# A change to a kernel

A Trainium2 kernel in raw Bass. Each change is traced through the code before it is run; then its result is given, and at the end why.

## The inputs

From the reference program:

~~~python
kernel_name = 'mk_cond_resid_d4_seqx_r8_8c8696'
~~~

The reference program's inputs, by name, type and shape:

~~~text
x: float32 [8, 256, 128]
cond_8: float32 [8, 8]
L0_cond_weight: float32 [8, 128, 128]
L0_cond_mask: float32 [128, 128]
L0_cond_bias: float32 [128]
L1_cond_W_base: float32 [128, 128]
L1_cond_b_base: float32 [128]
L1_cond_As: float32 [8, 16, 128]
L1_cond_Bs: float32 [8, 128, 16]
L2_cond_skill_gate: float32 [8, 128, 512]
L2_cond_skill_up: float32 [8, 128, 512]
L2_cond_skill_down: float32 [8, 512, 128]
L2_cond_shared_gate: float32 [128, 512]
L2_cond_shared_up: float32 [128, 512]
L2_cond_shared_down: float32 [512, 128]
L3_cond_W_up: float32 [8, 256, 128]
L3_cond_b_up: float32 [8, 256]
L3_cond_W_gate: float32 [8, 256, 128]
L3_cond_b_gate: float32 [8, 256]
L3_cond_W_down: float32 [8, 128, 256]
L3_cond_b_down: float32 [8, 128]
~~~

## The kernel

This version passes the check below. Parts that the changes do not touch are left out, as marked.

~~~python
from contextlib import ExitStack
import numpy as np
import concourse.bass as bass
from concourse import mybir
F32 = mybir.dt.float32
F32R = mybir.dt.float32r
I32 = mybir.dt.int32
ALU = mybir.AluOpType
ACT = mybir.ActivationFunctionType
AX_X = mybir.AxisListType.X
P = 128
B, S, D = 8, 256, 128
E = 8
RANK = 16
LORA_SCALE = 32.0 / RANK
I_MOE = 512
H_L3 = 256
TOKENS = B * S
PAIR = 2 * S
PAIRS = B // 2
SLAB = 3 * 256
SLAB_GU = 512
WIDE = 2 * SLAB_GU + 256
RAW_AT = SLAB_GU
DOWN_AT = 2 * SLAB_GU
HALVES = I_MOE // 256
SLABS_EXPERTS = E * HALVES
SLABS_L3 = E
MOE_LAYER_SCALE = 1.0 / 12
TBLK = D // RANK
UNITS_SHARED = PAIRS * 4
UNITS_ROUTED = B * 4
PREPS = UNITS_ROUTED + B
R0 = UNITS_SHARED
T0 = UNITS_SHARED + UNITS_ROUTED
W_SLOTS = 4
H_SLOTS = 4
DOWN_LAG = 3
ACC_AT = 2
ACC_BIAS = 2
WARM_UP = 3
HI_UNIT = {2: 0, 3: 1, 5: 2, 6: 3, 8: 4, 9: 5, 10: 6, 11: 7}
X2_AFTER_UNIT = {0: 1, 3: 2, 5: 3}
HI_L3_Q = {2 * e + 2: e for e in range(E)}
LO_L3_Q = {4 * k + 5: k for k in range(E // 2)}
BIAS_POOL_Q = 1
BIAS_DVE_Q = 8
POOL_SUMS = range(2, 4)
OUT_GROUPS = ((0, 1), (1, 2), (2, 3), (4, 5), (3, 4), (5, 6), (6, 7), (7, 8))
DMA = 16
C_COND = 0
C_ROW = C_COND + B * E
C_DIAG = C_ROW + B
C_RANK = C_DIAG + B * RANK
C_VECS = C_RANK + E
C_W = C_VECS + 2 + 5 * E
C_COLS = C_W + 4 * P
def build(nc, x_first, first_in, second_in, third_in, x_rest, slabs_moe, slabs_l3, slabs_shared, outT):
    with ExitStack() as ctx:
        def sb(name, shape, dt=F32):
            return ctx.enter_context(nc.sbuf_tensor(name, shape, dt))
        def bank(name):
            return ctx.enter_context(nc.psum_tensor(name, [P, 512], F32))
        def sem(name):
            return ctx.enter_context(nc.semaphore(name))
# ... lines 66 to 68 left out
        taken = [0]
        def early(*shape):
            n = int(np.prod(shape))
            at = taken[0]
            taken[0] += n
            part = scratch[:, at:at + n]
            return part if len(shape) == 1 else part.rearrange("p (a b) -> p a b", b=shape[1])
        x_res = sb("x_res", [P, TOKENS])
        cond_all = sb("cond_all", [P, C_COLS])
        second_sb = early(6, P)
        third_sb = early(4, P)
        zeros = early(S)
        cond_sb = cond_all[:, C_COND:C_ROW].rearrange("p (b e) -> p b e", e=E)
        cond_row = cond_all[:, C_ROW:C_DIAG]
        y_diag = cond_all[:, C_DIAG:C_RANK]
        rank_e = cond_all[:, C_RANK:C_VECS]
        lora_bT, mask = second_sb[:, 4, :], second_sb[:, 5, :]
        lora_a, w_baseT, ident, lora_aT = (third_sb[:, k, :] for k in range(4))
        w_l0_parts = [cond_all[:, C_W:C_COLS].rearrange("p (k o) -> p k o", o=P), second_sb[:, 0:4, :]]
        bias_l0, bias_l1 = cond_all[:, C_VECS:C_VECS + 1], cond_all[:, C_VECS + 1:C_VECS + 2]
        bias_l3 = cond_all[:, C_VECS + 2:C_W].rearrange("p (k e) -> p k e", e=E)
        cond_scaled = sb("cond_scaled", [P, B])
        lora_bw = early(B, P)
        base_i = early(P)
        a_bias_y = sb("a_bias_y", [P, B])
        w0_b = early(B, P)
        r1_b = early(B, P)
        m_b = early(B, P)
        c_b = sb("c_b", [P, B])
# ... lines 98 to 129 left out
        gate_ps = [bank("gate0"), bank("gate1")]
        up_ps = [bank("up0"), bank("up1"), bank("up2"), bank("up3")]
        acc_ps = ctx.enter_context(nc.psum_tensor("acc", [P, 2 * 512], F32))
        l3_up = [up_ps[0], up_ps[1], up_ps[3]]
        last_gate = [gate_ps[1][:, 0:S], gate_ps[0][:, 0:S]]
        last_up = [up_ps[1][:, 0:S], up_ps[3][:, 0:S]]
        m_banks = [gate_ps[0][:, 0:S], gate_ps[1][:, 0:S], up_ps[1][:, 0:S], acc_ps[:, S:2 * S]]
        d_first, d_second, d_third, d_x, d_x_rest = (
            sem(n) for n in ("d_first", "d_second", "d_third", "d_x", "d_x_rest"))
        d_expert = [sem(f"d_expert{e}") for e in range(E)]
        d_l3 = [sem(f"d_l3_{k}") for k in range(E // 2)]
        d_gu = [sem(f"d_gu{k}") for k in range(W_SLOTS)]
        moe_hi, moe_lo = sem("moe_hi"), sem("moe_lo")
        l3_hi, l3_lo = sem("l3_hi"), sem("l3_lo")
        d_shared = [sem("d_shared0"), sem("d_shared1")]
# ... lines 145 to 150 left out
            sem(n) for n in ("top1_ready", "top2_ready", "second_ready", "hit_ready", "key_ready", "first_ready"))
        sum_ready, total_ready, scale_ready, route_ready = (
            sem(n) for n in ("sum_ready", "total_ready", "scale_ready", "route_ready"))
        w0_sum, lora_sum = sem("w0_sum"), sem("lora_sum")
        w0_ready, r1_ready = sem("w0_ready"), sem("r1_ready")
        m_sum, m_ready = sem("m_sum"), sem("m_ready")
        a_bias_sum, a_bias_ready, c_sum = sem("a_bias_sum"), sem("a_bias_ready"), sem("c_sum")
        x2_first_sum, x2_sum, x2_ready, x2_hi_half, x2_hi, x2_lo = (
            sem(n) for n in ("x2_first_sum", "x2_sum", "x2_ready", "x2_hi_half", "x2_hi", "x2_lo"))
        shift_ready, exp_ready, table_ready = sem("shift_ready"), sem("exp_ready"), sem("table_ready")
        sh_hi_ready, sh_lo_ready = sem("sh_hi_ready"), sem("sh_lo_ready")
        gate_ready, up_ready = sem("gate_ready"), sem("up_ready")
        act_done, prod_done = sem("act_done"), sem("prod_done")
        h_hi_done, h_lo_done = sem("h_hi_done"), sem("h_lo_done")
        down_done = sem("down_done")
        acc_read = sem("acc_read")
# ... lines 167 to 170 left out
        def acc(group, n):
            return acc_ps[:, bass.ds((group % 2) * 512, n)]
        def l3_acc(t):
            return (acc(0, S), acc(1, S), up_ps[2][:, 0:S])[t % 3]
        def slab_of(engine, q):
            return engine.value_load(slab_at[0:1, bass.ds(q, 1)], min_val=0,
                                     max_val=(SLABS_EXPERTS + SLABS_L3 - 1) * WIDE)
        def slab_cols(at, offset, n):
            return slabs_flat[:, bass.ds(at + offset, n)]
        def hi_part(first, n):
            return slabs[:, first:first + n, 0:SLAB_GU]
        def raw_part(first, n):
            return slabs[:, first:first + n, RAW_AT:RAW_AT + SLAB_GU]
        def x2_ps(b):
            if b < 2:
                return up_ps[2 + b][:, 0:S]
            return acc_ps[:, 512 + (b % 2) * S:512 + (b % 2 + 1) * S]
        def h_of(u):
            return up_ps[u % 4][:] if u < T0 else l3_up[(u - T0) % 3][:]
        def rows(ap, b):
            return ap.unsqueeze(1).to_broadcast([P, b, ap.shape[-1]])
        slabs_flat = slabs[:].rearrange("p s w -> p (s w)")
        @block.sync
        def _(sp):
            sp.dma_start(cond_all[:, :], first_in).then_inc(d_first, DMA)
            sp.dma_start(second_sb[:, :, :], second_in).then_inc(d_second, DMA)
            sp.dma_start(third_sb[:, :, :], third_in).then_inc(d_third, DMA)
            sp.dma_start(x_res[:, 0:PAIR], x_first).then_inc(d_x, DMA)
            sp.dma_start(sh_raw[:, 0:SLAB], slabs_shared[0]).then_inc(d_shared[0], DMA)
            sp.dma_start(sh_raw[:, SLAB:], slabs_shared[1]).then_inc(d_shared[1], DMA)
            sp.dma_start(x_res[:, PAIR:], x_rest).then_inc(d_x_rest, DMA)
            for e in range(E):
                sp.dma_start(slabs[:, 2 * e:2 * e + 2, RAW_AT:], slabs_moe[:, 2 * e:2 * e + 2, :]).then_inc(d_expert[e], DMA)
            for k in range(E // 2):
                if k == 1:
                    sp.wait_ge(x2_sum, PAIRS - 1)
                first = SLABS_EXPERTS + 2 * k
                sp.dma_start(slabs[:, first:first + 2, RAW_AT:], slabs_l3[:, 2 * k:2 * k + 2, :]).then_inc(d_l3[k], DMA)
            sp.wait_ge(table_ready, 1)
            sp.wait_ge(moe_lo, E)
            for q in range(PREPS):
                if q == UNITS_ROUTED:
                    sp.wait_ge(l3_lo, E // 2)
                if q >= W_SLOTS:
                    sp.wait_ge(up_ready, R0 + q - W_SLOTS + 1)
                at = slab_of(sp, q)
                sp.dma_start(w_gu[:, q % W_SLOTS, :].bitcast(F32),
                             slab_cols(at, 0, 2 * SLAB_GU)).then_inc(d_gu[q % W_SLOTS], DMA)
            for first_b, after_b in OUT_GROUPS:
                last_b = after_b - 1
                if last_b in POOL_SUMS:
                    sp.wait_ge(summed, last_b - POOL_SUMS[0] + 1)
                else:
                    sp.wait_ge(acc_read, ACC_BIAS + PAIRS + B + last_b + 1)
                at = slice(first_b * S, after_b * S)
                sp.dma_start(outT[:, at], x_res[:, at]).then_inc(d_out, DMA)
            sp.wait_ge(d_out, len(OUT_GROUPS) * DMA)
        @block.tensor
        def _(pe):
            def mm(out, lhsT, rhs, start, stop):
                return nc.tensor.matmul(out, lhsT, rhs, start=start, stop=stop)
            def split_product(out, a_hi, a_lo, b_hi, b_lo, start=True, stop=True):
                mm(out, a_hi, b_hi, start, False)
                mm(out, a_hi, b_lo, False, False)
                return mm(out, a_lo, b_hi, False, stop)
            pe.wait_ge(zeros_ready, 1)
            for _ in range(WARM_UP):
                mm(acc_ps[:, 0:S], zeros[:, 0:P], zeros[:], True, True)
            for k in range(2):
                pe.wait_ge((d_first, d_second)[k], DMA)
                for i in range(4):
                    last = mm(up_ps[2 + k][:, i * P:(i + 1) * P], w_l0_parts[k][:, i, :], y_diag, True, True)
                last.then_inc(w0_sum, 1)
            pe.wait_ge(d_third, DMA)
            def lora(out, first_b, n):
                mm(out, lora_a, lora_bw[:, first_b:first_b + n, :].rearrange("p b o -> p (b o)"),
                   True, True).then_inc(lora_sum, 1)
            pe.wait_ge(bw_ready, 1)
            lora(gate_ps[0][:, 0:S], 0, 2)
            mm(acc_ps[:, 512:512 + B], lora_aT, bias_l0.to_broadcast([P, B]), True, True).then_inc(a_bias_sum, 1)
            pe.wait_ge(bw_ready, 2)
            lora(gate_ps[1][:], 2, 4)
            def matrix(p):
                pe.wait_ge(r1_ready, (1, 3, 3, 3)[p])
                pe.wait_ge(w0_ready, 2)
                if p == 3:
                    pe.wait_ge(acc_read, ACC_BIAS)
                for b in (2 * p, 2 * p + 1):
                    at = (b % 2) * P
                    last = mm(m_banks[p][:, at:at + P], w0_b[:, b, :], r1_b[:, b, :], True, True)
                last.then_inc(m_sum, 1)
            matrix(0)
            pe.wait_ge(bw_ready, 3)
            lora(up_ps[1][:, 0:S], 6, 2)
            pe.wait_ge(base_ready, 1)
            pe.wait_ge(a_bias_ready, 1)
            mm(acc_ps[:, 0:B], base_i[:], bias_l0.to_broadcast([P, B]), True, False)
            mm(acc_ps[:, 0:B], lora_bT, a_bias_y[:], False, True).then_inc(c_sum, 1)
            pe.wait_ge(d_x, DMA)
            def first_x2():
                pe.wait_ge(m_ready, 1)
                for b in range(2):
                    mm(x2_ps(b), m_b[:, b, :], x_res[:, b * S:(b + 1) * S], True, True).then_inc(x2_first_sum, 1)
            def x2(p):
                pe.wait_ge(m_ready, p + 1)
                pe.wait_ge(d_x_rest, DMA)
                if p == 1:
                    pe.wait_ge(a_bias_ready, 1)
                else:
                    pe.wait_ge(x2_ready, p)
                    pe.wait_ge(x2_lo, p)
                for k in range(2):
                    b = 2 * p + k
                    last = mm(x2_ps(b), m_b[:, b, :],
                              x_res[:, b * S:(b + 1) * S], True, True)
                last.then_inc(x2_sum, 1)
            def gate_free(u):
                if u >= 2:
                    pe.wait_ge(act_done, u - 1 if u <= T0 + 1 else T0 + 2 * (u - 1 - T0))
            def up_free(u):
                if u in (2, 3):
                    pe.wait_ge(x2_ready, 1)
                    pe.wait_ge(x2_lo, 1)
                elif u >= T0:
                    pe.wait_ge(h_lo_done, (T0 - 3, T0 - 2, T0)[u - T0] if u < T0 + 3 else u - 2)
                elif u >= 4:
                    pe.wait_ge(h_lo_done, u - 3)
            def up_bank(u):
                return up_ps[u % 4] if u < T0 else l3_up[(u - T0) % 3]
            def shared_up(p, c):
                u = 4 * p + c
                gate_free(u)
                up_free(u)
                at = (c // 2) * SLAB + (c % 2) * P
                tok = bass.ds(p * PAIR, PAIR)
                for out, off, done in ((gate_ps[c % 2], 0, gate_ready), (up_ps[c], 256, up_ready)):
                    w = slice(at + off, at + off + P)
                    split_product(out[:], sh_hi[:, w], sh_lo[:, w], x_hi[:, tok], x_lo[:, tok]).then_inc(done, 1)
            def first_shared_up():
                pe.wait_ge(x2_hi_half, 1)
                pe.wait_ge(x2_hi, 1)
                parts = ((gate_ps[0], slice(0, P), gate_ready), (up_ps[0], slice(256, 256 + P), up_ready))
                for out, w, _ in parts:
                    mm(out[:], sh_hi[:, w], x_hi[:, 0:PAIR], True, False)
                pe.wait_ge(sh_lo_ready, 1)
                for out, w, _ in parts:
                    mm(out[:], sh_lo[:, w], x_hi[:, 0:PAIR], False, False)
                pe.wait_ge(x2_lo, 1)
                for out, w, done in parts:
                    mm(out[:], sh_hi[:, w], x_lo[:, 0:PAIR], False, True).then_inc(done, 1)
            def hidden_split(u):
                pe.wait_ge(h_hi_done, u + 1)
                pe.wait_ge(h_lo_done, u + 1)
            def acc_bank_free(group):
                pe.wait_ge(acc_read, group + 1)
            def shared_down(p, c):
                u = 4 * p + c
                hidden_split(u)
                if c == 0:
                    acc_bank_free(p)
                if u == 0:
                    pe.wait_ge(m_ready, PAIRS)
                if u == 4:
                    pe.wait_ge(x2_ready, PAIRS)
                    pe.wait_ge(x2_lo, PAIRS)
                at = (c // 2) * SLAB + SLAB_GU + (c % 2) * P
                w = slice(at, at + P)
                split_product(acc(p, 512), sh_hi[:, w], sh_lo[:, w], h_hi[:, c, :], h_lo[:, c, :],
                              c == 0, c == 3).then_inc(down_done, 1)
            def weights_here(q):
                pe.wait_ge(d_gu[q % W_SLOTS], (q // W_SLOTS + 1) * DMA)
            def gate_up_split(q, off):
                slot = q % W_SLOTS
                return (w_gu[:, slot, off:off + P], w_gu[:, slot, SLAB_GU + off:SLAB_GU + off + P])
            def slab_up(u, q, b):
                gate_free(u)
                up_free(u)
                weights_here(q)
                tok = slice(b * S, (b + 1) * S)
                for out, off, done in ((gate_ps[u % 2], 0, gate_ready), (up_bank(u), 256, up_ready)):
                    for c in range(2):
                        w_hi, w_lo = gate_up_split(q, off + c * P)
                        last = split_product(out[:, c * S:(c + 1) * S], w_hi, w_lo, x_hi[:, tok], x_lo[:, tok])
                    last.then_inc(done, 1)
            def slab_down(u, q, out, start, stop):
                hidden_split(u)
                pe.wait_ge(wd_hi_done, q + 1)
                pe.wait_ge(wd_lo_done, q + 1)
                for c in range(2):
                    w = slice(c * P, (c + 1) * P)
                    h = slice(c * S, (c + 1) * S)
                    last = split_product(out, dn_hi[:, q % W_SLOTS, w], dn_lo[:, q % W_SLOTS, w],
                                         h_hi[:, u % H_SLOTS, h], h_lo[:, u % H_SLOTS, h],
                                         start and c == 0, stop and c == 1)
                last.then_inc(down_done, 1)
            def routed_down(q):
                b, j = q // 4, q % 4
                if j == 0:
                    acc_bank_free(PAIRS + b)
                slab_down(R0 + q, q, acc(b, S), j == 0, j == 3)
# ... lines 371 to 376 left out
            x2(X2_AFTER_UNIT[0])
            for u in range(1, UNITS_SHARED):
                p, c = u // 4, u % 4
                if p == 0:
                    pe.wait_ge(sh_hi_ready, c // 2 + 1)
                    pe.wait_ge(sh_lo_ready, c // 2 + 1)
                    pe.wait_ge(m_ready, 3)
                if c == 0:
                    pe.wait_ge(x2_hi, p + 1)
                    pe.wait_ge(x2_lo, p + 1)
                shared_up(p, c)
                if u >= DOWN_LAG:
                    shared_down((u - DOWN_LAG) // 4, (u - DOWN_LAG) % 4)
# ... lines 390 to 397 left out
            def l3_down(t):
                if t < 2:
                    acc_bank_free(PAIRS + B + t)
                elif t == 2:
                    pe.wait_ge(h_lo_done, T0 - 1)
                elif t >= 3:
                    pe.wait_ge(acc_read, ACC_BIAS + PAIRS + B + t - 2)
                slab_down(T0 + t, UNITS_ROUTED + t, l3_acc(t), True, True)
            def last_gate_up():
# ... lines 407 to 419 left out
            def last_down():
# ... lines 421 to 424 left out
                for c in range(2):
# ... lines 426 to 429 left out
                    last = split_product(l3_acc(t), dn_hi[:, t % 4, w], dn_lo[:, t % 4, w],
                                         h_hi[:, t % 4, h], h_lo[:, t % 4, h], c == 0, c == 1)
                last.then_inc(down_done, 1)
            for t in range(B):
                pe.wait_ge(x3_hi, t + 1)
# ... lines 435 to 447 left out
        def _(act):
            act.wait_ge(shift_ready, 1)
            nc.scalar.activation(expd[:], shifted[:], ACT.Exp).then_inc(exp_ready, 1)
            act.wait_ge(d_second, DMA)
            act.wait_ge(scaled_ready, 1)
            for group in ((0, 1), (2, 3, 4, 5), (6, 7)):
                for b in group:
                    last = nc.scalar.activation(lora_bw[:, b], lora_bT, ACT.Identity, scale=cond_scaled[:, b:b + 1])
                last.then_inc(bw_ready, 1)
            def round_shared(k):
                act.wait_ge(d_shared[k], DMA)
                at = slice(k * SLAB, (k + 1) * SLAB)
                nc.scalar.activation(sh_hi[:, at], sh_raw[:, at], ACT.Copy).then_inc(sh_hi_ready, 1)
            def round_x2(p):
                act.wait_ge(x2_sum, p)
                for b in (2 * p, 2 * p + 1):
                    last = nc.scalar.activation(x_hi[:, b * S:(b + 1) * S], x2_ps(b), ACT.Identity, bias=c_b[:, b:b + 1])
                last.then_inc(x2_hi, 1)
            round_shared(0)
            act.wait_ge(top2_ready, 1)
            act.wait_ge(zeros_ready, 2)
            nc.scalar.activation(exp_pick[:], shift_pick[:], ACT.Exp).then_inc(second_ready, 1)
            nc.scalar.activation(table_first[:, 0:1], cond_sb[:, 0, 0:1], ACT.Gelu_apprx_tanh)
            act.wait_ge(x2_first_sum, 1)
            act.wait_ge(acc_read, ACC_BIAS)
            nc.scalar.activation(x_hi[:, 0:S], x2_ps(0), ACT.Identity, bias=c_b[:, 0:1]).then_inc(x2_hi_half, 1)
            round_shared(1)
            def gelu(u):
                act.wait_ge(gate_ready, u + 1)
                if u >= 2:
                    act.wait_ge(prod_done, u - 1)
                nc.scalar.activation(h_act[:, u % 2, :], gate_ps[u % 2][:], ACT.Gelu_apprx_tanh).then_inc(act_done, 1)
            def round_h(u):
                act.wait_ge(prod_done, u + 1)
                if u >= H_SLOTS:
                    act.wait_ge(down_done, u + 1 - H_SLOTS)
                nc.scalar.activation(h_hi[:, u % H_SLOTS, :], h_of(u), ACT.Copy).then_inc(h_hi_done, 1)
            def round_expert(e):
                act.wait_ge(d_expert[e], DMA)
                nc.scalar.activation(hi_part(2 * e, 2).bitcast(F32R), raw_part(2 * e, 2), ACT.Copy).then_inc(moe_hi, 1)
            def round_l3(e):
                act.wait_ge(d_l3[e // 2], DMA)
                first = SLABS_EXPERTS + e
                nc.scalar.activation(hi_part(first, 1).bitcast(F32R), raw_part(first, 1), ACT.Copy).then_inc(l3_hi, 1)
            def round_down(q):
                at = slab_of(act, q)
                if q >= W_SLOTS:
                    act.wait_ge(down_done, R0 + q - W_SLOTS + 1)
                nc.scalar.activation(dn_hi[:, q % W_SLOTS, :], slab_cols(at, DOWN_AT, 256),
                                     ACT.Copy).then_inc(wd_hi_done, 1)
# ... lines 498 to 512 left out
            def add_bias(t):
                act.wait_ge(down_done, T0 + t + 1)
                act.wait_ge(acc_read, ACC_BIAS + PAIRS + B + t)
                nc.scalar.activation(out_part[:, t - POOL_SUMS[0], :], l3_acc(t), ACT.Identity,
                                     bias=bias_b[:, 4, t:t + 1]).then_inc(acc_read, 1)
# ... lines 518 to 546 left out
        def _(pool):
            steps = [0]
            def then(ins):
                steps[0] += 1
                ins.then_inc(pool_step, 1)
                pool.wait_ge(pool_step, steps[0])
            def over_e(ap):
                return ap.unsqueeze(2).to_broadcast([P, B, E])
            def lo_shared(k):
                at = slice(k * SLAB, (k + 1) * SLAB)
                pool.wait_ge(d_shared[k], DMA)
                pool.wait_ge(sh_hi_ready, k + 1)
                nc.gpsimd.tensor_tensor(sh_lo[:, at], sh_raw[:, at],
                                        sh_hi[:, at].bitcast(F32), ALU.subtract).then_inc(sh_lo_ready, 1)
            pool.wait_ge(top1_ready, 1)
            nc.gpsimd.tensor_tensor(shifted[:], cond_sb, over_e(top1[:]), ALU.subtract).then_inc(shift_ready, 1)
            pool.wait_ge(d_third, DMA)
            nc.gpsimd.tensor_tensor(base_i[:], ident, w_baseT, ALU.add).then_inc(base_ready, 1)
            pool.wait_ge(hit_ready, 1)
            nc.gpsimd.tensor_tensor(key[:], hit[:, 1], rows(rank_e, B), ALU.mult).then_inc(key_ready, 1)
            lo_shared(0)
            pool.wait_ge(first_ready, 1)
            table = slab_at[0:1, 0:UNITS_ROUTED].rearrange("p (b k h) -> p k b h", k=2, h=HALVES)
            for k in range(2):
# ... lines 571 to 573 left out
            nc.gpsimd.tensor_scalar(slab_at[0:1, UNITS_ROUTED:], first[0:1, 0], -float(WIDE),
                                    float((SLABS_EXPERTS + E) * WIDE), ALU.mult, ALU.add).then_inc(table_ready, 1)
            lo_shared(1)
            pool.wait_ge(second_ready, 1)
            pool.wait_ge(sum_ready, 1)
            then(nc.gpsimd.tensor_tensor(w_pick[:], exp_pick[:], rows(exp_sum[:], 2), ALU.mult))
            nc.gpsimd.tensor_tensor(w_sum[:], w_pick[:, 0], w_pick[:, 1], ALU.add).then_inc(total_ready, 1)
            pool.wait_ge(scale_ready, 1)
            then(nc.gpsimd.tensor_tensor(w_norm[:], w_pick[:], rows(w_sum[:], 2), ALU.mult))
            nc.gpsimd.tensor_scalar(w_part[:], w_norm[:], 1.0 - MOE_LAYER_SCALE, None, ALU.mult)
            then(nc.gpsimd.tensor_scalar(w_rest[:], w_norm[:], MOE_LAYER_SCALE, None, ALU.mult))
            nc.gpsimd.tensor_tensor(w_route[:].rearrange("p (b k) -> p k b", k=2), w_rest[:], w_part[:],
                                    ALU.add).then_inc(route_ready, 1)
            for e in range(E):
                pool.wait_ge(moe_hi, e + 1)
                nc.gpsimd.tensor_tensor(raw_part(2 * e, 2).bitcast(F32R), raw_part(2 * e, 2), hi_part(2 * e, 2),
                                        ALU.subtract).then_inc(moe_lo, 1)
            def lo_down(q):
                at = slab_of(pool, q)
                pool.wait_ge(wd_hi_done, q + 1)
                nc.gpsimd.tensor_tensor(dn_lo[:, q % W_SLOTS, :], slab_cols(at, DOWN_AT, 256),
                                        dn_hi[:, q % W_SLOTS, :].bitcast(F32), ALU.subtract).then_inc(wd_lo_done, 1)
            def lo_x3(b):
                pool.wait_ge(x3_hi, b + 1)
                at = slice(b * S, (b + 1) * S)
                nc.gpsimd.tensor_tensor(x_lo[:, at], x_res[:, at], x_hi[:, at].bitcast(F32),
                                        ALU.subtract).then_inc(x3_lo, 1)
            def lo_l3(k):
                pool.wait_ge(l3_hi, 2 * k + 2)
                first = SLABS_EXPERTS + 2 * k
                nc.gpsimd.tensor_tensor(raw_part(first, 2).bitcast(F32R), raw_part(first, 2), hi_part(first, 2),
                                        ALU.subtract).then_inc(l3_lo, 1)
# ... lines 606 to 616 left out
            def add_residual(t):
                pool.wait_ge(acc_read, ACC_BIAS + PAIRS + B + t + 1)
                at = slice(t * S, (t + 1) * S)
                nc.gpsimd.tensor_tensor(x_res[:, at], out_part[:, t - POOL_SUMS[0], :], x_res[:, at],
                                        ALU.add).then_inc(summed, 1)
            for q in range(UNITS_ROUTED, PREPS):
                if q == PREPS - 1:
# ... lines 624 to 629 left out
        def _(dve):
            V = nc.vector
            steps = [0]
            def then(ins):
                steps[0] += 1
                ins.then_inc(dve_step, 1)
                dve.wait_ge(dve_step, steps[0])
            def over_e(ap):
                return ap.unsqueeze(2).to_broadcast([P, B, E])
            def choose_biases():
                then(V.tensor_reduce(bias_b[:], bias_prod[:], AX_X, ALU.add))
            V.memset(zeros[:], 0.0).then_inc(zeros_ready, 1)
            V.memset(shift_pick[:, 0], 0.0).then_inc(zeros_ready, 1)
            dve.wait_ge(d_first, DMA)
            V.tensor_scalar(cond_scaled[:], cond_row, LORA_SCALE, None, ALU.mult).then_inc(scaled_ready, 1)
            V.tensor_reduce(top1[:], cond_sb, AX_X, ALU.max).then_inc(top1_ready, 1)
            dve.wait_ge(top1_ready, 1)
            then(V.tensor_tensor(hit[:, 0], cond_sb, over_e(top1[:]), ALU.is_equal))
            then(V.tensor_tensor(key[:], hit[:, 0], rows(rank_e, B), ALU.mult))
            then(V.tensor_reduce(first[:, 0], key[:], AX_X, ALU.max))
            then(V.tensor_tensor(one_hot[:], rows(rank_e, B), over_e(first[:, 0]), ALU.is_equal))
            dve.wait_ge(d_second, DMA)
            def mask_w0(k):
                dve.wait_ge(w0_sum, k + 1)
                kk = slice(4 * k, 4 * k + 4)
                V.tensor_tensor(
                    w0_b[:].rearrange("o b (k t) -> o k b t", t=RANK)[:, kk],
                    up_ps[2 + k][:].rearrange("o (k b t) -> o k b t", k=4, t=RANK),
                    mask.rearrange("o (k t) -> o k t", t=RANK)[:, kk].unsqueeze(2).to_broadcast([P, 4, B, RANK]),
                    ALU.mult).then_inc(w0_ready, 1)
            mask_w0(0)
            dve.wait_ge(shift_ready, 1)
            then(V.scalar_tensor_tensor(rest[:], one_hot[:], -3.0e38, shifted[:], ALU.mult, ALU.add))
            V.tensor_reduce(shift_pick[:, 1], rest[:], AX_X, ALU.max).then_inc(top2_ready, 1)
            dve.wait_ge(top2_ready, 1)
            V.tensor_tensor(hit[:, 1], rest[:], over_e(shift_pick[:, 1]), ALU.is_equal).then_inc(hit_ready, 1)
            mask_w0(1)
            dve.wait_ge(base_ready, 1)
            def add_base(k, first_b, n, bank):
                dve.wait_ge(lora_sum, k + 1)
                V.tensor_tensor(r1_b[:, first_b:first_b + n, :], bank.rearrange("c (b o) -> c b o", b=n),
                                rows(base_i[:], n), ALU.add).then_inc(r1_ready, 1)
            def combine(k):
                dve.wait_ge(m_sum, k + 1)
                bb = slice(2 * k, 2 * k + 2)
                V.tensor_tensor(m_b[:, bb, :], m_banks[k].rearrange("c (b o) -> c b o", b=2),
                                r1_b[:, bb, :], ALU.add).then_inc(m_ready, 1)
            add_base(0, 0, 2, gate_ps[0][:, 0:S])
            dve.wait_ge(a_bias_sum, 1)
            V.tensor_tensor(a_bias_y[:], acc_ps[:, 512:512 + B], cond_scaled[:], ALU.mult).then_inc(a_bias_ready, 1)
            add_base(1, 2, 4, gate_ps[1][:])
            dve.wait_ge(r1_ready, 1)
            combine(0)
            add_base(2, 6, 2, up_ps[1][:, 0:S])
            dve.wait_ge(key_ready, 1)
            V.tensor_reduce(first[:, 1], key[:], AX_X, ALU.max).then_inc(first_ready, 1)
            dve.wait_ge(c_sum, 1)
            V.tensor_scalar(c_b[:], acc_ps[:, 0:B], bias_l1, None, ALU.add).then_inc(acc_read, ACC_BIAS)
            dve.wait_ge(acc_read, ACC_BIAS)
            dve.wait_ge(x2_first_sum, 2)
            V.tensor_scalar(x_hi[:, S:2 * S], x2_ps(1), c_b[:, 1:2], None, ALU.add).then_inc(x2_hi, 1)
            def split_x2(p):
                dve.wait_ge(x2_hi, p + 1)
                for b in (2 * p, 2 * p + 1):
                    at = slice(b * S, (b + 1) * S)
                    last = V.scalar_tensor_tensor(x_lo[:, at], x2_ps(b), c_b[:, b:b + 1], x_hi[:, at].bitcast(F32),
                                                  ALU.add, ALU.subtract)
                last.then_inc(x2_lo, 1)
            def keep_x2(p):
                for b in (2 * p, 2 * p + 1):
                    at = slice(b * S, (b + 1) * S)
                    last = V.tensor_scalar(x_res[:, at], x2_ps(b), c_b[:, b:b + 1], None, ALU.add)
                last.then_inc(x2_ready, 1)
            dve.wait_ge(x2_hi_half, 1)
            split_x2(0)
            dve.wait_ge(r1_ready, 3)
            combine(1)
            combine(2)
            keep_x2(0)
            def lo_h(u):
                dve.wait_ge(h_hi_done, u + 1)
                V.tensor_tensor(h_lo[:, u % H_SLOTS, :], h_of(u),
                                h_hi[:, u % H_SLOTS, :].bitcast(F32), ALU.subtract).then_inc(h_lo_done, 1)
            def product(u, weight=None):
                k = u % 2
                dve.wait_ge(act_done, u + 1)
                dve.wait_ge(up_ready, u + 1)
                if weight is None:
                    ins = V.tensor_tensor(h_of(u), h_act[:, k, :], h_of(u), ALU.mult)
                else:
                    ins = V.scalar_tensor_tensor(h_of(u), h_act[:, k, :], weight, h_of(u), ALU.mult, ALU.mult)
                ins.then_inc(prod_done, 1)
            def add_acc(group, n, down):
                at = slice(group * n, (group + 1) * n)
                dve.wait_ge(down_done, down)
                V.tensor_tensor(x_res[:, at], acc(group, n), x_res[:, at], ALU.add).then_inc(acc_read, 1)
            def round_x3(b):
                dve.wait_ge(acc_read, ACC_BIAS + PAIRS + b + 1)
                at = slice(b * S, (b + 1) * S)
                V.tensor_copy(x_hi[:, at], x_res[:, at]).then_inc(x3_hi, 1)
            def weigh():
                dve.wait_ge(exp_ready, 1)
                then(V.tensor_reduce(exp_sum[:], expd[:], AX_X, ALU.add))
                V.reciprocal(exp_sum[:], exp_sum[:]).then_inc(sum_ready, 1)
            def normalise():
                dve.wait_ge(total_ready, 1)
                V.reciprocal(w_sum[:], w_sum[:]).then_inc(scale_ready, 1)
# ... lines 737 to 767 left out
            def finish(t):
                dve.wait_ge(down_done, T0 + t + 1)
                at = slice(t * S, (t + 1) * S)
                V.scalar_tensor_tensor(x_res[:, at], l3_acc(t), bias_b[:, 4, t:t + 1], x_res[:, at],
                                       ALU.add, ALU.add).then_inc(acc_read, 1)
# ... lines 773 to 790 left out
            for c in range(2):
# ... lines 792 to 794 left out
                V.scalar_tensor_tensor(last_up[c], last_up[c], bias_b[:, 2 + c, t:t + 1],
                                       h_act[:, t % 2, at], ALU.add, ALU.mult).then_inc(prod_done, 1)
                if c == 0:
                    lo_h(u - 1)
            dve.wait_ge(acc_read, ACC_BIAS + PAIRS + B + 4)
            finish(4)
            for c in range(2):
# ... lines 802 to 807 left out
def cond_layout(cond, vecs, w_l0):
    p = np.arange(P)
    c = np.zeros((P, C_COLS), np.float32)
    c[:, C_COND:C_ROW] = cond.reshape(1, B * E)
    c[:, C_ROW:C_DIAG] = cond.T[p // RANK]
    diag = c[:, C_DIAG:C_RANK].reshape(P, B, RANK)
    diag[p, :, p % RANK] = cond.T[p // RANK]
    c[:, C_DIAG:C_RANK] = diag.reshape(P, B * RANK)
    c[:, C_RANK:C_VECS] = E - np.arange(E)
    c[:, C_VECS:C_W] = vecs
    c[:, C_W:] = w_l0.reshape(P, 4 * P)
    return c
def kernel(x, cond_8, L0_cond_weight, L0_cond_mask, L0_cond_bias, L1_cond_W_base, L1_cond_b_base,
           L1_cond_As, L1_cond_Bs, L2_cond_skill_gate, L2_cond_skill_up, L2_cond_skill_down,
           L2_cond_shared_gate, L2_cond_shared_up, L2_cond_shared_down, L3_cond_W_up, L3_cond_b_up,
           L3_cond_W_gate, L3_cond_b_gate, L3_cond_W_down, L3_cond_b_down):
    import concourse.bacc as bacc
    from concourse.bass_utils import run_bass_kernel_spmd
    a = np.asarray
    cat = np.concatenate
    def moe_slabs(gate, up, down):
        n = gate.shape[0]
        cols = [w.reshape(n, D, HALVES, 256).transpose(1, 0, 2, 3) for w in (gate, up)]
        rows = down.reshape(n, HALVES, 2, P, D).transpose(3, 0, 1, 2, 4).reshape(P, n, HALVES, 2 * D)
        return cat([*cols, rows], axis=3).reshape(P, n * HALVES, SLAB)
    up3, gate3 = (a(w).transpose(2, 0, 1) for w in (L3_cond_W_up, L3_cond_W_gate))
    down3 = a(L3_cond_W_down).transpose(2, 0, 1).reshape(2, P, E, D).transpose(1, 2, 0, 3).reshape(P, E, 2 * D)
    slabs_moe = moe_slabs(a(L2_cond_skill_gate), a(L2_cond_skill_up), a(L2_cond_skill_down))
    slabs_l3 = cat([up3, gate3, down3], axis=2)
    slabs_shared = moe_slabs(a(L2_cond_shared_gate)[None], a(L2_cond_shared_up)[None],
                             a(L2_cond_shared_down)[None]).reshape(P, HALVES * SLAB)
    w_l0 = a(L0_cond_weight).reshape(E, D, TBLK, RANK).transpose(0, 3, 2, 1).reshape(P, TBLK, D)
    second = cat([w_l0[:, 4:], a(L1_cond_Bs).transpose(0, 2, 1).reshape(P, 1, D), a(L0_cond_mask)[:, None]], axis=1)
    third = np.stack([a(L1_cond_As).reshape(P, D), a(L1_cond_W_base).T, np.eye(P, dtype=np.float32),
                      a(L1_cond_As).reshape(P, D).T], axis=1)
    chunks = [a(v).reshape(E, 2, P).transpose(2, 1, 0).reshape(P, 2 * E) for v in (L3_cond_b_up, L3_cond_b_gate)]
    vecs = cat([a(L0_cond_bias)[:, None], a(L1_cond_b_base)[:, None], *chunks, a(L3_cond_b_down).T], axis=1)
    xT = a(x).transpose(2, 0, 1).reshape(P, TOKENS)
    data = {
        "x_first": xT[:, 0:PAIR], "x_rest": xT[:, PAIR:], "first_in": cond_layout(a(cond_8), vecs, w_l0[:, 0:4]),
        "second_in": second, "third_in": third,
        "slabs_moe": slabs_moe, "slabs_l3": slabs_l3, "slabs_shared": slabs_shared.reshape(P, HALVES, SLAB).transpose(1, 0, 2),
    }
    data = {k: np.ascontiguousarray(v) for k, v in data.items()}
    nc = bacc.Bacc("TRN2", target_bir_lowering=False, num_devices=1, dynamic_dma_scratch_size=1024)
    args = {k: nc.dram_tensor(k, v.shape, F32, kind="ExternalInput").ap() for k, v in data.items()}
    outT = nc.dram_tensor("outT", (P, TOKENS), F32, kind="ExternalOutput").ap()
    build(nc, outT=outT, **args)
    r = run_bass_kernel_spmd(nc, [data], core_ids=[0])
    got = r.results[0]["outT"]
    return np.ascontiguousarray(got.reshape(P, B, S).transpose(1, 2, 0))
~~~

## The check

Each version is built for the chip and then run in the instruction-level simulator with its race detector on. The run must end, and the outputs must be finite and agree with the reference within bounds. A version can fail by a data race, a semaphore race, a deadlock, NaN or inf, wrong values, a read of memory that it has not written, or a refusal by the build. The simulator fills memory that was never written with NaN and refuses most reads of bytes that still belong to an earlier tile.

## Change 1, to the kernel above

~~~diff
--- before.py
+++ after.py
@@ -38,7 +38,7 @@
 DOWN_LAG = 3
 ACC_AT = 2
 ACC_BIAS = 2
-WARM_UP = 3
+WARM_UP = (256, 256, 128)
 HI_UNIT = {2: 0, 3: 1, 5: 2, 6: 3, 8: 4, 9: 5, 10: 6, 11: 7}
 X2_AFTER_UNIT = {0: 1, 3: 2, 5: 3}
 HI_L3_Q = {2 * e + 2: e for e in range(E)}
@@ -54,8 +54,8 @@
 C_RANK = C_DIAG + B * RANK
 C_VECS = C_RANK + E
 C_W = C_VECS + 2 + 5 * E
-C_COLS = C_W + 4 * P
-def build(nc, x_first, first_in, second_in, third_in, x_rest, slabs_moe, slabs_l3, slabs_shared, outT):
+C_COLS = C_W + 2 * P
+def build(nc, x_first, first_in, second_in, third_in, fourth_in, x_rest, slabs_moe, slabs_l3, slabs_shared, outT):
     with ExitStack() as ctx:
         def sb(name, shape, dt=F32):
             return ctx.enter_context(nc.sbuf_tensor(name, shape, dt))
@@ -75,16 +75,19 @@
             return part if len(shape) == 1 else part.rearrange("p (a b) -> p a b", b=shape[1])
         x_res = sb("x_res", [P, TOKENS])
         cond_all = sb("cond_all", [P, C_COLS])
-        second_sb = early(6, P)
+        second_sb = early(5, P)
         third_sb = early(4, P)
-        zeros = early(S)
+        fourth_sb = early(3, P)
+        zeros = early(P)
         cond_sb = cond_all[:, C_COND:C_ROW].rearrange("p (b e) -> p b e", e=E)
         cond_row = cond_all[:, C_ROW:C_DIAG]
         y_diag = cond_all[:, C_DIAG:C_RANK]
         rank_e = cond_all[:, C_RANK:C_VECS]
-        lora_bT, mask = second_sb[:, 4, :], second_sb[:, 5, :]
-        lora_a, w_baseT, ident, lora_aT = (third_sb[:, k, :] for k in range(4))
-        w_l0_parts = [cond_all[:, C_W:C_COLS].rearrange("p (k o) -> p k o", o=P), second_sb[:, 0:4, :]]
+        lora_bT, mask, lora_a = second_sb[:, 4, :], third_sb[:, 2, :], third_sb[:, 3, :]
+        w_baseT, ident, lora_aT = (fourth_sb[:, k, :] for k in range(3))
+        w_l0_blocks = [cond_all[:, C_W + k * P:C_W + (k + 1) * P] for k in range(2)]
+        w_l0_blocks += [second_sb[:, k, :] for k in range(4)]
+        w_l0_blocks += [third_sb[:, k, :] for k in range(2)]
         bias_l0, bias_l1 = cond_all[:, C_VECS:C_VECS + 1], cond_all[:, C_VECS + 1:C_VECS + 2]
         bias_l3 = cond_all[:, C_VECS + 2:C_W].rearrange("p (k e) -> p k e", e=E)
         cond_scaled = sb("cond_scaled", [P, B])
@@ -134,8 +137,8 @@
         last_gate = [gate_ps[1][:, 0:S], gate_ps[0][:, 0:S]]
         last_up = [up_ps[1][:, 0:S], up_ps[3][:, 0:S]]
         m_banks = [gate_ps[0][:, 0:S], gate_ps[1][:, 0:S], up_ps[1][:, 0:S], acc_ps[:, S:2 * S]]
-        d_first, d_second, d_third, d_x, d_x_rest = (
-            sem(n) for n in ("d_first", "d_second", "d_third", "d_x", "d_x_rest"))
+        d_first, d_second, d_third, d_fourth, d_x, d_x_rest = (
+            sem(n) for n in ("d_first", "d_second", "d_third", "d_fourth", "d_x", "d_x_rest"))
         d_expert = [sem(f"d_expert{e}") for e in range(E)]
         d_l3 = [sem(f"d_l3_{k}") for k in range(E // 2)]
         d_gu = [sem(f"d_gu{k}") for k in range(W_SLOTS)]
@@ -154,6 +157,7 @@
         w0_sum, lora_sum = sem("w0_sum"), sem("lora_sum")
         w0_ready, r1_ready = sem("w0_ready"), sem("r1_ready")
         m_sum, m_ready = sem("m_sum"), sem("m_ready")
+        r1_first, m_first_sum, m_first = sem("r1_first"), sem("m_first_sum"), sem("m_first")
         a_bias_sum, a_bias_ready, c_sum = sem("a_bias_sum"), sem("a_bias_ready"), sem("c_sum")
         x2_first_sum, x2_sum, x2_ready, x2_hi_half, x2_hi, x2_lo = (
             sem(n) for n in ("x2_first_sum", "x2_sum", "x2_ready", "x2_hi_half", "x2_hi", "x2_lo"))
@@ -195,6 +199,7 @@
             sp.dma_start(cond_all[:, :], first_in).then_inc(d_first, DMA)
             sp.dma_start(second_sb[:, :, :], second_in).then_inc(d_second, DMA)
             sp.dma_start(third_sb[:, :, :], third_in).then_inc(d_third, DMA)
+            sp.dma_start(fourth_sb[:, :, :], fourth_in).then_inc(d_fourth, DMA)
             sp.dma_start(x_res[:, 0:PAIR], x_first).then_inc(d_x, DMA)
             sp.dma_start(sh_raw[:, 0:SLAB], slabs_shared[0]).then_inc(d_shared[0], DMA)
             sp.dma_start(sh_raw[:, SLAB:], slabs_shared[1]).then_inc(d_shared[1], DMA)
@@ -234,32 +239,42 @@
                 mm(out, a_hi, b_lo, False, False)
                 return mm(out, a_lo, b_hi, False, stop)
             pe.wait_ge(zeros_ready, 1)
-            for _ in range(WARM_UP):
-                mm(acc_ps[:, 0:S], zeros[:, 0:P], zeros[:], True, True)
-            for k in range(2):
-                pe.wait_ge((d_first, d_second)[k], DMA)
-                for i in range(4):
-                    last = mm(up_ps[2 + k][:, i * P:(i + 1) * P], w_l0_parts[k][:, i, :], y_diag, True, True)
-                last.then_inc(w0_sum, 1)
-            pe.wait_ge(d_third, DMA)
+            for n in WARM_UP:
+                mm(acc_ps[:, 0:n], zeros[:], zeros[:, 0:1].to_broadcast([P, n]), True, True)
+            for k in range(TBLK):
+                if k == 0:
+                    pe.wait_ge(d_first, DMA)
+                elif k == 2:
+                    pe.wait_ge(d_second, DMA)
+                elif k == 6:
+                    pe.wait_ge(d_third, DMA)
+                block_sum = mm(up_ps[2 + k // 4][:, (k % 4) * P:(k % 4 + 1) * P], w_l0_blocks[k], y_diag, True, True)
+                if k % 4 == 3:
+                    block_sum.then_inc(w0_sum, 1)
             def lora(out, first_b, n):
                 mm(out, lora_a, lora_bw[:, first_b:first_b + n, :].rearrange("p b o -> p (b o)"),
                    True, True).then_inc(lora_sum, 1)
             pe.wait_ge(bw_ready, 1)
             lora(gate_ps[0][:, 0:S], 0, 2)
+            pe.wait_ge(d_fourth, DMA)
             mm(acc_ps[:, 512:512 + B], lora_aT, bias_l0.to_broadcast([P, B]), True, True).then_inc(a_bias_sum, 1)
             pe.wait_ge(bw_ready, 2)
             lora(gate_ps[1][:], 2, 4)
+            def first_matrix():
+                pe.wait_ge(w0_ready, 2)
+                for b in range(2):
+                    pe.wait_ge(r1_first, b + 1)
+                    mm(m_banks[0][:, b * P:(b + 1) * P], w0_b[:, b, :], r1_b[:, b, :], True, True).then_inc(m_first_sum, 1)
             def matrix(p):
-                pe.wait_ge(r1_ready, (1, 3, 3, 3)[p])
-                pe.wait_ge(w0_ready, 2)
+                pe.wait_ge(r1_ready, 2)
+                pe.wait_ge(w0_ready, 4)
                 if p == 3:
                     pe.wait_ge(acc_read, ACC_BIAS)
                 for b in (2 * p, 2 * p + 1):
                     at = (b % 2) * P
                     last = mm(m_banks[p][:, at:at + P], w0_b[:, b, :], r1_b[:, b, :], True, True)
                 last.then_inc(m_sum, 1)
-            matrix(0)
+            first_matrix()
             pe.wait_ge(bw_ready, 3)
             lora(up_ps[1][:, 0:S], 6, 2)
             pe.wait_ge(base_ready, 1)
@@ -268,11 +283,11 @@
             mm(acc_ps[:, 0:B], lora_bT, a_bias_y[:], False, True).then_inc(c_sum, 1)
             pe.wait_ge(d_x, DMA)
             def first_x2():
-                pe.wait_ge(m_ready, 1)
                 for b in range(2):
+                    pe.wait_ge(m_first, b + 1)
                     mm(x2_ps(b), m_b[:, b, :], x_res[:, b * S:(b + 1) * S], True, True).then_inc(x2_first_sum, 1)
             def x2(p):
-                pe.wait_ge(m_ready, p + 1)
+                pe.wait_ge(m_ready, p)
                 pe.wait_ge(d_x_rest, DMA)
                 if p == 1:
                     pe.wait_ge(a_bias_ready, 1)
@@ -329,7 +344,7 @@
                 if c == 0:
                     acc_bank_free(p)
                 if u == 0:
-                    pe.wait_ge(m_ready, PAIRS)
+                    pe.wait_ge(m_ready, PAIRS - 1)
                 if u == 4:
                     pe.wait_ge(x2_ready, PAIRS)
                     pe.wait_ge(x2_lo, PAIRS)
@@ -380,7 +395,7 @@
                 if p == 0:
                     pe.wait_ge(sh_hi_ready, c // 2 + 1)
                     pe.wait_ge(sh_lo_ready, c // 2 + 1)
-                    pe.wait_ge(m_ready, 3)
+                    pe.wait_ge(m_ready, 2)
                 if c == 0:
                     pe.wait_ge(x2_hi, p + 1)
                     pe.wait_ge(x2_lo, p + 1)
@@ -463,11 +478,11 @@
                 for b in (2 * p, 2 * p + 1):
                     last = nc.scalar.activation(x_hi[:, b * S:(b + 1) * S], x2_ps(b), ACT.Identity, bias=c_b[:, b:b + 1])
                 last.then_inc(x2_hi, 1)
-            round_shared(0)
             act.wait_ge(top2_ready, 1)
             act.wait_ge(zeros_ready, 2)
             nc.scalar.activation(exp_pick[:], shift_pick[:], ACT.Exp).then_inc(second_ready, 1)
             nc.scalar.activation(table_first[:, 0:1], cond_sb[:, 0, 0:1], ACT.Gelu_apprx_tanh)
+            round_shared(0)
             act.wait_ge(x2_first_sum, 1)
             act.wait_ge(acc_read, ACC_BIAS)
             nc.scalar.activation(x_hi[:, 0:S], x2_ps(0), ACT.Identity, bias=c_b[:, 0:1]).then_inc(x2_hi_half, 1)
@@ -560,7 +575,7 @@
                                         sh_hi[:, at].bitcast(F32), ALU.subtract).then_inc(sh_lo_ready, 1)
             pool.wait_ge(top1_ready, 1)
             nc.gpsimd.tensor_tensor(shifted[:], cond_sb, over_e(top1[:]), ALU.subtract).then_inc(shift_ready, 1)
-            pool.wait_ge(d_third, DMA)
+            pool.wait_ge(d_fourth, DMA)
             nc.gpsimd.tensor_tensor(base_i[:], ident, w_baseT, ALU.add).then_inc(base_ready, 1)
             pool.wait_ge(hit_ready, 1)
             nc.gpsimd.tensor_tensor(key[:], hit[:, 1], rows(rank_e, B), ALU.mult).then_inc(key_ready, 1)
@@ -648,43 +663,49 @@
             then(V.tensor_tensor(key[:], hit[:, 0], rows(rank_e, B), ALU.mult))
             then(V.tensor_reduce(first[:, 0], key[:], AX_X, ALU.max))
             then(V.tensor_tensor(one_hot[:], rows(rank_e, B), over_e(first[:, 0]), ALU.is_equal))
-            dve.wait_ge(d_second, DMA)
-            def mask_w0(k):
+            dve.wait_ge(d_third, DMA)
+            def mask_w0(k, first_b, n):
                 dve.wait_ge(w0_sum, k + 1)
                 kk = slice(4 * k, 4 * k + 4)
                 V.tensor_tensor(
-                    w0_b[:].rearrange("o b (k t) -> o k b t", t=RANK)[:, kk],
-                    up_ps[2 + k][:].rearrange("o (k b t) -> o k b t", k=4, t=RANK),
-                    mask.rearrange("o (k t) -> o k t", t=RANK)[:, kk].unsqueeze(2).to_broadcast([P, 4, B, RANK]),
+                    w0_b[:].rearrange("o b (k t) -> o k b t", t=RANK)[:, kk, first_b:first_b + n],
+                    up_ps[2 + k][:].rearrange("o (k b t) -> o k b t", k=4, t=RANK)[:, :, first_b:first_b + n],
+                    mask.rearrange("o (k t) -> o k t", t=RANK)[:, kk].unsqueeze(2).to_broadcast([P, 4, n, RANK]),
                     ALU.mult).then_inc(w0_ready, 1)
-            mask_w0(0)
+            mask_w0(0, 0, 2)
             dve.wait_ge(shift_ready, 1)
             then(V.scalar_tensor_tensor(rest[:], one_hot[:], -3.0e38, shifted[:], ALU.mult, ALU.add))
             V.tensor_reduce(shift_pick[:, 1], rest[:], AX_X, ALU.max).then_inc(top2_ready, 1)
             dve.wait_ge(top2_ready, 1)
             V.tensor_tensor(hit[:, 1], rest[:], over_e(shift_pick[:, 1]), ALU.is_equal).then_inc(hit_ready, 1)
-            mask_w0(1)
+            mask_w0(1, 0, 2)
             dve.wait_ge(base_ready, 1)
             def add_base(k, first_b, n, bank):
                 dve.wait_ge(lora_sum, k + 1)
                 V.tensor_tensor(r1_b[:, first_b:first_b + n, :], bank.rearrange("c (b o) -> c b o", b=n),
                                 rows(base_i[:], n), ALU.add).then_inc(r1_ready, 1)
             def combine(k):
-                dve.wait_ge(m_sum, k + 1)
+                dve.wait_ge(m_sum, k)
                 bb = slice(2 * k, 2 * k + 2)
                 V.tensor_tensor(m_b[:, bb, :], m_banks[k].rearrange("c (b o) -> c b o", b=2),
                                 r1_b[:, bb, :], ALU.add).then_inc(m_ready, 1)
-            add_base(0, 0, 2, gate_ps[0][:, 0:S])
+            dve.wait_ge(lora_sum, 1)
+            for b in range(2):
+                V.tensor_tensor(r1_b[:, b, :], gate_ps[0][:, b * P:(b + 1) * P], base_i[:], ALU.add).then_inc(r1_first, 1)
             dve.wait_ge(a_bias_sum, 1)
             V.tensor_tensor(a_bias_y[:], acc_ps[:, 512:512 + B], cond_scaled[:], ALU.mult).then_inc(a_bias_ready, 1)
+            mask_w0(0, 2, 6)
+            dve.wait_ge(r1_first, 2)
+            for b in range(2):
+                dve.wait_ge(m_first_sum, b + 1)
+                V.tensor_tensor(m_b[:, b, :], m_banks[0][:, b * P:(b + 1) * P], r1_b[:, b, :], ALU.add).then_inc(m_first, 1)
+            mask_w0(1, 2, 6)
             add_base(1, 2, 4, gate_ps[1][:])
-            dve.wait_ge(r1_ready, 1)
-            combine(0)
+            dve.wait_ge(c_sum, 1)
+            V.tensor_scalar(c_b[:], acc_ps[:, 0:B], bias_l1, None, ALU.add).then_inc(acc_read, ACC_BIAS)
             add_base(2, 6, 2, up_ps[1][:, 0:S])
             dve.wait_ge(key_ready, 1)
             V.tensor_reduce(first[:, 1], key[:], AX_X, ALU.max).then_inc(first_ready, 1)
-            dve.wait_ge(c_sum, 1)
-            V.tensor_scalar(c_b[:], acc_ps[:, 0:B], bias_l1, None, ALU.add).then_inc(acc_read, ACC_BIAS)
             dve.wait_ge(acc_read, ACC_BIAS)
             dve.wait_ge(x2_first_sum, 2)
             V.tensor_scalar(x_hi[:, S:2 * S], x2_ps(1), c_b[:, 1:2], None, ALU.add).then_inc(x2_hi, 1)
@@ -702,7 +723,7 @@
                 last.then_inc(x2_ready, 1)
             dve.wait_ge(x2_hi_half, 1)
             split_x2(0)
-            dve.wait_ge(r1_ready, 3)
+            dve.wait_ge(r1_ready, 2)
             combine(1)
             combine(2)
             keep_x2(0)
@@ -815,7 +836,7 @@
     c[:, C_DIAG:C_RANK] = diag.reshape(P, B * RANK)
     c[:, C_RANK:C_VECS] = E - np.arange(E)
     c[:, C_VECS:C_W] = vecs
-    c[:, C_W:] = w_l0.reshape(P, 4 * P)
+    c[:, C_W:] = w_l0.reshape(P, 2 * P)
     return c
 def kernel(x, cond_8, L0_cond_weight, L0_cond_mask, L0_cond_bias, L1_cond_W_base, L1_cond_b_base,
            L1_cond_As, L1_cond_Bs, L2_cond_skill_gate, L2_cond_skill_up, L2_cond_skill_down,
@@ -837,15 +858,16 @@
     slabs_shared = moe_slabs(a(L2_cond_shared_gate)[None], a(L2_cond_shared_up)[None],
                              a(L2_cond_shared_down)[None]).reshape(P, HALVES * SLAB)
     w_l0 = a(L0_cond_weight).reshape(E, D, TBLK, RANK).transpose(0, 3, 2, 1).reshape(P, TBLK, D)
-    second = cat([w_l0[:, 4:], a(L1_cond_Bs).transpose(0, 2, 1).reshape(P, 1, D), a(L0_cond_mask)[:, None]], axis=1)
-    third = np.stack([a(L1_cond_As).reshape(P, D), a(L1_cond_W_base).T, np.eye(P, dtype=np.float32),
-                      a(L1_cond_As).reshape(P, D).T], axis=1)
+    as_, base = a(L1_cond_As).reshape(P, D), a(L1_cond_W_base).T
+    second = cat([w_l0[:, 2:6], a(L1_cond_Bs).transpose(0, 2, 1).reshape(P, 1, D)], axis=1)
+    third = cat([w_l0[:, 6:], a(L0_cond_mask)[:, None], as_[:, None]], axis=1)
+    fourth = np.stack([base, np.eye(P, dtype=np.float32), as_.T], axis=1)
     chunks = [a(v).reshape(E, 2, P).transpose(2, 1, 0).reshape(P, 2 * E) for v in (L3_cond_b_up, L3_cond_b_gate)]
     vecs = cat([a(L0_cond_bias)[:, None], a(L1_cond_b_base)[:, None], *chunks, a(L3_cond_b_down).T], axis=1)
     xT = a(x).transpose(2, 0, 1).reshape(P, TOKENS)
     data = {
-        "x_first": xT[:, 0:PAIR], "x_rest": xT[:, PAIR:], "first_in": cond_layout(a(cond_8), vecs, w_l0[:, 0:4]),
-        "second_in": second, "third_in": third,
+        "x_first": xT[:, 0:PAIR], "x_rest": xT[:, PAIR:], "first_in": cond_layout(a(cond_8), vecs, w_l0[:, 0:2]),
+        "second_in": second, "third_in": third, "fourth_in": fourth,
         "slabs_moe": slabs_moe, "slabs_l3": slabs_l3, "slabs_shared": slabs_shared.reshape(P, HALVES, SLAB).transpose(1, 0, 2),
     }
     data = {k: np.ascontiguousarray(v) for k, v in data.items()}
~~~

### Trace

1. Hunks in order.
 - `WARM_UP`: three widths, 256, 256, 128.
 - `C_COLS`: two weight blocks in place of four.
 - `second_sb` 5 blocks, `third_sb` 4, new `fourth_sb` 3, `zeros` P columns; views renamed; `w_l0_blocks` is a list of eight.
 - New semaphores `d_fourth`, `r1_first`, `m_first_sum`, `m_first`; a new load.
 - PE: warm-up, block loop over banks up2/up3, `first_matrix` per batch in gate0, waits in `matrix`, `first_x2`, `x2`, `shared_down` and the unit loop.
 - ACT: `round_shared(0)` later. Pool: waits `d_fourth`.
 - DVE: `mask_w0` cut by batch into four calls; per-batch adds on gate0; `c_b` earlier; `combine` renumbered.
 - Host: weight blocks split 0:2, 2:6, 6:8; `fourth` stacked.

2. Layout and host arrays. `first_in` carries blocks 0 and 1, and `C_COLS - C_W = 2 * P` matches `w_l0.reshape(P, 2 * P)`. `second` has blocks 2..5 and B, so five; `lora_bT` is index 4. `third` has blocks 6, 7, mask, A; `mask` is index 2 and `lora_a` index 3. `fourth` is base, identity, A transposed, in the order of the unpacking. All names agree. `early` total goes from 45 blocks to 46 (5+4+3+1+8+1+8+8+8), 128 columns more. The size of `scratch` stands in left-out lines 66 to 68, so that total cannot be tested.

3. Loads against first reads. Block k=0 follows `d_first`, k=2 follows `d_second`, k=6 follows `d_third`; `lora_a` is read after k=6, so it is present. `lora_aT` follows `pe.wait_ge(d_fourth, DMA)`. Pool reads `ident` and `w_baseT` after `d_fourth`. DVE reads `mask` after `dve.wait_ge(d_third, DMA)`. ACT reads `lora_bT` after `d_second`, PE after the same. Nothing unwritten is read here.

4. Warm-up operands. `zeros[:, 0:1].to_broadcast([P, n])` is a 256- or 128-column moving operand, the same form as `bias_l0.to_broadcast([P, B])`; outputs stay inside one bank of `acc_ps`. The memset covers P columns and `zeros[:]` is P by P. Legal.

5. Could the order deadlock? ACT now waits `top2_ready` before `round_shared(0)`. DVE reaches `top2_ready` after `w0_sum` 1 and `shift_ready`; Pool gives `shift_ready` before it waits `sh_hi_ready`. Pool's `hit_ready` comes from DVE without ACT. PE's `first_matrix` needs `w0_ready` 2, given by `mask_w0(0, 0, 2)` and `mask_w0(1, 0, 2)`, both ahead of DVE's `m_first_sum` wait. `c_sum` needs `base_ready` and `a_bias_ready`, both given before DVE waits on it. `lora_sum` 3 comes before `c_sum` on PE. No cycle in the printed lines.

6. Counts. `r1_ready` now has two increments, `add_base(1)` and `add_base(2)`; `matrix` waits 2. `w0_ready` has four; `matrix` waits 4. `m_sum` counts matrices 1, 2, 3 and `combine(k)` waits k. `m_ready` reaches 3; `x2(p)` waits p and `shared_down` waits `PAIRS - 1` = 3. These sums come out right.

7. Gate0, batch by batch. DVE runs
 `V.tensor_tensor(r1_b[:, b, :], gate_ps[0][:, b * P:(b + 1) * P], base_i[:], ALU.add).then_inc(r1_first, 1)`
 for b=0 and b=1. PE runs `pe.wait_ge(r1_first, b + 1)` and then writes `m_banks[0][:, b * P:(b + 1) * P]`, where `m_banks[0]` is `gate_ps[0][:, 0:S]`. With `r1_first` at 1, PE may write columns 0:128 while DVE's b=1 add reads columns 128:256. Is anything between them? `w0_ready` 2 was met by the two earlier masks, and `lora_sum` lies behind. Nothing holds the write until `r1_first` 2. Bytes are disjoint, but the bank and all four quadrants are the same. The Trainium skill, on PSUM, says that a TensorE write and a VectorE read on one bank and quadrant at once collide even with disjoint columns, and that guarding must go by bank and quadrant. PE may still be delayed by its preceding loras, so overlap depends on timing, but the pair is unordered.

8. The return trip has the same shape. DVE's `dve.wait_ge(m_first_sum, b + 1)` lets the b=0 add read gate0 columns 0:128 at value 1. PE's b=1 matmul needs only `r1_first` 2, already given: DVE itself waits `dve.wait_ge(r1_first, 2)` before these adds. So PE issues b=0 and b=1 back to back, and the read of half 0 is unordered with the write of half 1 in the same bank. The older form raised `m_sum` once, after both matmuls.

9. Bank up3 and `first_x2`. The removed `pe.wait_ge(m_ready, 1)` stood after both full masks. Now PE waits `m_first` b+1 and writes `x2_ps(b)`: up2 columns 0:256 for b=0, up3 columns 0:256 for b=1. For up2 the last earlier reader is `mask_w0(0, 2, 6)`, issued on DVE before the adds that raise `m_first`; the Trainium skill gives VectorE a strict FIFO queue, subject to its warning about dependent reads, and a completed later add leaves that earlier read finished. For up3 the reader is `mask_w0(1, 2, 6)`, issued after the loop that raises `m_first` to 2. Its view covers columns (k, b, t) with b from 2 to 7, so within 0:256 it reads 32..127 and 160..255. The b=1 write covers exactly those bytes.

10. Does another wait order that write? PE passes `bw_ready` 3, `base_ready`, `a_bias_ready` and `d_x`; none comes after `mask_w0(1, 2, 6)`. Only `matrix`'s `w0_ready` 4 would, and whether a `matrix` call precedes `first_x2()` lies in left-out lines 371 to 376. If none does, the mask for batches 2..7 may also read overwritten values. That part stays open, while steps 7 and 8 do not need it.

11. Other PSUM places. `matrix(1)` writes gate1 after `r1_ready` 2, past `add_base(1)`. `matrix(2)` writes up1 after `add_base(2)`. `matrix(3)` in acc bank 0 waits `acc_read` for `c_b`. `a_bias_y` reads acc bank 1 while the c matmuls use bank 0, and those wait `a_bias_ready`. `first_shared_up` enters gate0 after `x2_hi`, which DVE raises after both `m_first` adds. All ordered.

12. Ranking. Deadlock, unwritten reads and counts show no fault. The first pair met is gate0: PE's write against DVE's neighbouring read, then the read of half 0 against the write of half 1, both unordered on a shared bank; the overwrite of up3 under `mask_w0(1, 2, 6)` follows, if no `matrix` call precedes. The forecast is a data race, with a PSUM bank conflict or the up3 overlap reported.

Verdict before the run: it fails with a data race (chance of passing: 11 in 100).

### Result

The version failed with a data race.

~~~text
PsumBankConflict: PSUM bank conflict (core 0): PE WRITE(gate0) and the earlier DVE READ(gate0) both use PSUM bank 0, partitions 0-31, and nothing orders them: the earlier instruction is DVE instruction #15 and engine PE is only synchronized with DVE instructions through #14.
Prior Instruction I-3910 : DVE TensorTensor out=[dt.float32@slabs_set+28288:[[30720, 128], [1, 128]]] in=[dt.float32@gate0_set+128:[[512, 128], [1, 128]], dt.float32@slabs_set+27008:[[30720, 128], [1, 128]]] op=AluOpType.add  update:S[r1_first]++1
Current Instruction I-714 :  PE Matmult wait:S[r1_first]>=1 out=[dt.float32@gate0_set:[[512, 128], [1, 128]]] in=[dt.float32@slabs_set+28160:[[30720, 128], [1, 128]], dt.float32@slabs_set+27136:[[30720, 128], [1, 128]]] start_tensor_calc=True stop_tensor_calc=True tile_size=(128, 128) tile_position=(0, 0)  update:S[m_first_sum]++1
~~~

## Trying a fix

Step 7 found this: PE Matmult I-714 writes gate0 columns 0:128 at `r1_first` 1, while DVE instruction #15, I-3910, reads 128:256; PE is synchronized only through #14. Bank-wide waits must replace the per-half waits, also for step 8's return trip; step 9's up3 read needs `w0_ready` 4.

~~~diff
--- before.py
+++ after.py
@@ -263,6 +263,6 @@
             def first_matrix():
                 pe.wait_ge(w0_ready, 2)
+                pe.wait_ge(r1_first, 2)
                 for b in range(2):
-                    pe.wait_ge(r1_first, b + 1)
                     mm(m_banks[0][:, b * P:(b + 1) * P], w0_b[:, b, :], r1_b[:, b, :], True, True).then_inc(m_first_sum, 1)
             def matrix(p):
@@ -286,4 +286,5 @@
                 for b in range(2):
                     pe.wait_ge(m_first, b + 1)
+                    pe.wait_ge(w0_ready, 3 + b)
                     mm(x2_ps(b), m_b[:, b, :], x_res[:, b * S:(b + 1) * S], True, True).then_inc(x2_first_sum, 1)
             def x2(p):
@@ -697,6 +698,6 @@
             mask_w0(0, 2, 6)
             dve.wait_ge(r1_first, 2)
+            dve.wait_ge(m_first_sum, 2)
             for b in range(2):
-                dve.wait_ge(m_first_sum, b + 1)
                 V.tensor_tensor(m_b[:, b, :], m_banks[0][:, b * P:(b + 1) * P], r1_b[:, b, :], ALU.add).then_inc(m_first, 1)
             mask_w0(1, 2, 6)
~~~

Both gate0 reads now finish before either matrix write, and both writes before either `m_first` add. `first_x2` enters up3 only after `mask_w0(1, 2, 6)` has raised `w0_ready` to 4; that mask needs only `w0_sum` 2, so no waiting cycle arises. All awaited totals are reached. The remaining risk is a hidden fault in left-out calls; the message's r1_b offsets and row length suggest that the scratch space suffices, so a pass is likely. Chance of passing: 88 in 100.

The patched version passed the check.

The pass confirms the gate0 repair, both directions patched together, though not on a chip. It gives up the per-half overlap on gate0, keeping the split adds and `m_first`. The up3 wait was not tested alone, and `w0_ready` 3 repeats what `m_first` 1 gives. "Bank-wide waits must replace" is false: separate banks per half would also serve. "That mask needs only `w0_sum` 2" is false: DVE first waits `m_first_sum` 2, which PE raises earlier.

## Why change 1 failed

The deciding rule is on the Trainium skill's PSUM page and the check enforces it: order by bank and quadrant, since disjoint columns still collide.

Before the change, `add_base(0, 0, 2, gate_ps[0][:, 0:S])` raised `r1_ready` once, after the whole read, and `m_sum` rose once after both matmuls.

A run on a chip could go wrong: the page reports errors and wrong data when such accesses overlap.

The trace in hindsight. Step 7 decided it, naming the exact pair in the message.

Step 9, "covers exactly those bytes", is false: the b=1 write covers up3 columns 0 to 255, 256 in all, of which the mask reads 192.

Step 10, "Only `matrix`'s `w0_ready` 4 would", is false: `matrix` also waits `r1_ready` 2, raised by `add_base(2)` after that mask on DVE.

Step 8's return race is real by the code, though the message does not report it. The up3 doubt rests on left-out lines 371 to 376 and no run settles it for the failing version; the patched version waits for `w0_ready` 4 before the b=1 write. Step 2's scratch total is settled as fitting: the patched version keeps that layout and passed.

To carry over. When one PSUM read or write with a single semaphore increment is split into parts that signal separately, check whether the other engine's next access can enter the same bank and quadrant after the first signal, even at disjoint columns.
